# A change to a kernel

A Trainium2 kernel in raw Bass. Each change is traced through the code before it is run; then its result is given, and at the end why.

## The inputs

From the reference program:

~~~python
kernel_name = 'mk_gps_d4_gnn_r32_4ba3d9'
~~~

The reference program's inputs, by name, type and shape:

~~~text
x: float32 [3125, 256]
src: int32 [50000]
dst: int32 [50000]
edge_attr_128: float32 [50000, 128]
edge_type_2: int32 [50000]
L0_gnn_W1: float32 [256, 256]
L0_gnn_att_src1: float32 [4, 64]
L0_gnn_att_dst1: float32 [4, 64]
L0_gnn_b1: float32 [256]
L0_gnn_W2: float32 [256, 256]
L0_gnn_att_src2: float32 [4, 64]
L0_gnn_att_dst2: float32 [4, 64]
L0_gnn_b2: float32 [256]
L0_mix_Wq: float32 [256, 256]
L0_mix_bq: float32 [256]
L0_mix_Wk: float32 [256, 256]
L0_mix_bk: float32 [256]
L0_mix_Wv: float32 [256, 256]
L0_mix_bv: float32 [256]
L0_mix_Wfc: float32 [256, 256]
L0_mix_bfc: float32 [256]
L0_ffn_gate_w: float32 [256, 8]
L0_ffn_gate_b: float32 [8]
L0_ffn_W1: float32 [8, 256, 512]
L0_ffn_b1: float32 [8, 512]
L0_ffn_W2: float32 [8, 512, 256]
L0_ffn_b2: float32 [8, 256]
L1_gnn_W1: float32 [256, 256]
L1_gnn_W2: float32 [256, 256]
L1_mix_w_qkv: float32 [256, 768]
L1_mix_b_qkv: float32 [768]
L1_mix_kln_g: float32 [32]
L1_mix_kln_b: float32 [32]
L1_mix_vln_g: float32 [32]
L1_mix_vln_b: float32 [32]
L1_mix_w1: float32 [256, 256]
L1_mix_b1: float32 [256]
L1_mix_w2: float32 [256, 256]
L1_mix_b2: float32 [256]
L1_ffn_gate_w: float32 [256, 8]
L1_ffn_gate_b: float32 [8]
L1_ffn_w1: float32 [8, 256, 1024]
L1_ffn_b1: float32 [8, 1024]
L1_ffn_w2: float32 [8, 1024, 256]
L1_ffn_b2: float32 [8, 256]
L2_gnn_Wn: float32 [256, 256]
L2_gnn_bn: float32 [256]
L2_gnn_We: float32 [256, 128]
L2_gnn_be: float32 [256]
L2_gnn_attn: float32 [1, 1, 256]
L2_mix_W_qkv: float32 [256, 384]
L2_mix_W_out: float32 [128, 256]
L2_mix_b_out: float32 [256]
L2_ffn_gate_w: float32 [256, 16]
L2_ffn_gate_b: float32 [16]
L2_ffn_w1: float32 [16, 256, 512]
L2_ffn_b1: float32 [16, 512]
L2_ffn_w2: float32 [16, 512, 256]
L2_ffn_b2: float32 [16, 256]
L2_ffn_gamma: float32 [256]
L2_ffn_beta: float32 [256]
L3_gnn_Wk: float32 [2, 256, 256]
L3_gnn_Wq: float32 [2, 256, 256]
L3_gnn_Wv: float32 [2, 256, 256]
L3_gnn_Wa: float32 [2, 256, 256]
L3_gnn_Watt: float32 [2, 32, 2, 8, 8]
L3_gnn_Wmsg: float32 [2, 32, 2, 8, 8]
L3_gnn_pri: float32 [2, 32, 2]
L3_gnn_skip: float32 [2]
L3_mix_w_qkv: float32 [1536, 256]
L3_mix_w_out: float32 [256, 512]
L3_mix_b_out: float32 [256]
L3_ffn_router_w: float32 [8, 256]
L3_ffn_w1: float32 [8, 256, 256]
L3_ffn_b1: float32 [8, 256]
L3_ffn_w2: float32 [8, 256, 256]
L3_ffn_b2: float32 [8, 256]
~~~

## The kernel

This version passes the check below. Parts that the changes do not touch are left out, as marked.

~~~python
from contextlib import ExitStack
import concourse.bass as bass
from concourse import mybir
F32 = mybir.dt.float32
BF16 = mybir.dt.bfloat16
I32 = mybir.dt.int32
U32 = mybir.dt.uint32
ALU = mybir.AluOpType
ACT = mybir.ActivationFunctionType
AX = mybir.AxisListType
N, D, E = 3125, 256, 50000
P = 125
# ... lines 13 to 34 left out
def piped(eng, count, stages, unroll=4):
    first = -(-(max(lag for lag, _ in stages) + unroll) // unroll) * unroll
# ... lines 37 to 56 left out
        self.core, self.nc, self.name = core, core.nc, name
# ... lines 58 to 71 left out
    def psum(self, name, shape, dt=F32):
        return self.ctx.enter_context(self.nc.psum_tensor(f"{self.name}_{name}", shape, dt))
    def sem(self, name):
        self.sems.append(self.nc.alloc_semaphore(f"{self.name}_{name}"))
        return self.sems[-1]
# ... lines 77 to 79 left out
    core.ident = keep.sb("ident", [128, 128])
    core.ones = keep.sb("ones", [128, 128])
    core.tri = keep.sb("tri", [128, 128])
    core.low = keep.sb("low", [128, 128])
    core.iota = keep.sb("iota", [128, 128])
    core.iotap = keep.sb("iotap", [128, 1])
    core.minusp = keep.sb("minusp", [128, 1])
# ... lines 87 to 102 left out
def sort_edges(core, keep):
    ins = core.ins
    core.e_src = keep.sb("e_src", [128, TE], I32)
    core.e_srct = keep.sb("e_srct", [128, TE], I32)
    core.e_row = keep.sb("e_row", [128, TE])
    core.e_minusrow = keep.sb("e_minusrow", [128, TE])
    core.e_loc = keep.sb("e_loc", [128, TE])
    core.e_first = keep.sb("e_first", [128, TE])
    core.t_dst = keep.sb("t_dst", [104, 4])
    core.t_open = keep.sb("t_open", [104, 4])
    core.e_ee = keep.sb("e_ee", [128, TE])
    core.e_blk = keep.sb("e_blk", [1, TE], I32)
    core.locrow = core.dram("locrow", (TE * 128,))
    core.locrow16 = core.dram("locrow16", (TE * 128,), BF16)
    core.resets = core.dram("resets", (2, TE, 128))
    core.chain = core.dram("chain", (3, 2 * TE))
# ... lines 119 to 128 left out
    with Phase(core, "prep") as keep2:
        dstc = keep2.sb("dst", [128, EC])
# ... lines 131 to 153 left out
        with Phase(core, "digits") as ph:
# ... lines 155 to 176 left out
            def _(sp):
                for dst, src in ((si, "src"), (di, "dst"), (ti, "edge_type_2")):
                    sp.dma_start(dst[:, 0:WHOLE], ins[src][0:128 * WHOLE].rearrange("(p t) -> p t", p=128)).then_inc(loaded, 16)
                sp.dma_start(web[:, :, 0:128], ins["L2_gnn_We"].rearrange("(k p) c -> p k c", p=128)).then_inc(loaded, 16)
                with core.nc.allow_non_contiguous_dma(reason="two short columns"):
# ... lines 182 to 184 left out
                    for dst, src in ((si, "src"), (di, "dst"), (ti, "edge_type_2")):
                        sp.dma_start(dst[0:LEFT, WHOLE:WHOLE + 1], ins[src][128 * WHOLE:E].rearrange("(p o) -> p o", o=1)).then_inc(loaded, 16)
                sp.wait_ge(rows_out, 2)
                for i, rows in enumerate((dstrows, lorows)):
                    sp.dma_start(rows.rearrange("(j r) p -> r j p", r=RC), rowsb[:, i, :, :]).then_inc(stored, 16)
# ... lines 190 to 211 left out
            def _(act):
                for i in range(2):
                    act.wait_ge(turned, i + 1)
                    act.copy(rowsb[:, i, :, :], pt[:, :, :]).then_inc(rows_out, 1)
# ... lines 216 to 455 left out
    with Phase(core, "cols") as ph:
        R, J = 104, 4
# ... lines 458 to 463 left out
        first = ph.sb("first", [R, J, 128])
# ... lines 465 to 475 left out
        loaded, cols, turned, rows, stored, windows = (ph.sem("loaded"), ph.sem("cols"), ph.sem("turned"), ph.sem("rows"),
# ... lines 477 to 480 left out
        def _(sp):
            sp.dma_start(rc[:, :, :], recs.rearrange("(p t) w -> p t w", p=128)[:, 0:TE, :]).then_inc(loaded, 16)
            sp.wait_ge(rows, 1)
# ... lines 484 to 520 left out
        def _(v):
# ... lines 522 to 531 left out
            v.sem_inc(rows, 1)
            v.wait_ge(windows, 48)
            here, before, after = (win[:, i, :, :] for i in range(3))
# ... lines 535 to 586 left out
def edge_pass(core, name, kind, H, CT, acc, refs, crow, table, idx, look=None, early=None):
    nc = core.nc
    NCH, R, HT = TE // CT, CT * H, CT // 2
# ... lines 590 to 597 left out
    with Phase(core, name) as ph:
# ... lines 599 to 608 left out
        rows = ph.psum("rows", [R, 512])
# ... lines 610 to 626 left out
        s_hot, s_found, s_prod, s_raw, s_rows, s_top, s_back, s_x, s_ex, s_msg, s_here, s_out, s_staged, s_added = (
            ph.sem(n) for n in ("hot", "found", "prod", "raw", "rows", "top", "back", "x", "ex", "msg", "here", "out", "staged", "added"))
# ... lines 629 to 682 left out
        def _(pe):
# ... lines 684 to 708 left out
            def turn(k, b):
# ... lines 710 to 712 left out
                pe.transpose(rows[:, 0:128], raw[:, b % 2, :, :].rearrange("p t h -> p (t h)"), core.ident[:, :]).then_inc(s_rows, 1)
            def turn_back(k, b):
                pe.wait_ge(s_top, k + 1)
                if later(k, 1):
                    pe.wait_ge(s_x, k)
                pe.nop(nofuse=True)
                pe.transpose(back[:, 0:R], top[:, b % 2, :], core.ident[0:R, 0:R]).then_inc(s_back, 1)
# ... lines 720 to 739 left out
        def _(act):
# ... lines 741 to 752 left out
            def exponent(k, b):
                act.wait_ge(s_x, k + 1)
                to = ex[:, b % 2, :].unsqueeze(2) if kind == "ee" else g[:, b, :, X:X + H]
                act.activation(to, x[:, b % 2, :, :], ACT.Exp).then_inc(s_ex, 1)
            def take(h):
                def body(k, b):
# ... lines 759 to 763 left out
                    for t in range(h * HT, h * HT + HT):
                        act.wait_ge(s_out, CT * k + t + 1)
                        act.copy(stage[lo:P + 1, b % 2, t, :], out[lo:P + 1, t % 4, 0:WO]).then_inc(s_staged, 1)
# ... lines 767 to 776 left out
        def _(v):
# ... lines 778 to 793 left out
            def score(k, b):
                v.wait_ge(s_g[b], every(k, b, NB, 16 * CT))
                if later(k):
                    v.wait_ge(s_back, k - 1)
                    v.wait_ge(s_x, k - 1)
# ... lines 799 to 846 left out
            def less(k, b):
# ... lines 848 to 852 left out
                v.tensor_tensor(x[:, b % 2, :, :], raw[:, b % 2, :, :], backv, ALU.subtract).then_inc(s_x, 1)
# ... lines 854 to 882 left out
def edge_join(core, name, H, CT, acc, refs, crow, tops):
    NCH, R, J = TE // CT, CT * H, 4
    WA = D + 2 * H
    WC = WA + (H + 1 if tops else 0)
    with Phase(core, name) as ph:
# ... lines 888 to 892 left out
        part = ph.sb("part", [104, J, WC])
# ... lines 894 to 904 left out
        def _(sp):
            for i in range(3):
                sp.dma_start(rule[:, i, :], core.chain[i, :].partition_broadcast(H)).then_inc(loaded, 16)
            for j in range(J):
                sp.dma_start(part[:, j, 0:D + H], crow[104 * j:104 * j + 104, :]).then_inc(parts_in, 16)
# ... lines 910 to 989 left out
def move(core, name, pairs):
    with Phase(core, name) as ph:
# ... lines 992 to 994 left out
        def _(sp):
            with core.nc.allow_non_contiguous_dma(reason="short rows"):
                for dst, src in pairs:
                    sp.dma_start(dst, src).then_inc(moved, 16)
# ... lines 999 to 1017 left out
def normalize(core, name, src, dst, G=1, gain=None):
    C = src.shape[2]
    W = C // G
    with Phase(core, name) as ph:
# ... lines 1022 to 1072 left out
        def _(act):
            for i in range(NT // TQ if G > 1 else 0):
# ... lines 1075 to 1077 left out
                act.activation(sq[:, i % 2, :, :], dst[:, i * TQ:(i + 1) * TQ, :], ACT.Square).then_inc(squared, 1)
            act.wait_ge(var, 1)
            act.activation(sd[:, :], ve[:, :], ACT.Sqrt).then_inc(root, 1)
def project(core, name, src, w, M, use, bias=None, table=None):
    mode, dst = use
    cuts = [(c, min(c + 512, M)) for c in range(0, M, 512)]
    with Phase(core, name) as ph:
        rows = ph.sb("rows", [P, 4, D])
# ... lines 1086 to 1088 left out
        if mode == "pass":
            dst = ph.sb("passing", [P, 4, M])
        s_stored = [ph.sem(f"stored{b}") for b in range(4)]
        s_rows, s_turn, s_xt, s_mm, s_used = ph.sem("rows"), ph.sem("turned"), ph.sem("xt"), ph.sem("mm"), ph.sem("used")
# ... lines 1093 to 1095 left out
        def _(pe):
            def turn(t, b):
                pe.wait_ge(s_rows, t + 1)
                if later(t):
                    pe.wait_ge(s_xt, t - 1)
# ... lines 1101 to 1103 left out
            def multiply(t, b):
                pe.wait_ge(s_xt, t + 1)
# ... lines 1106 to 1110 left out
                mm.then_inc(s_mm, 1)
            piped(pe, NT, [(0, turn), (2, multiply)])
        @block.scalar
        def _(act):
            def lay(t, b):
                act.wait_ge(s_turn, t + 1)
                if later(t, 4):
                    act.wait_ge(s_mm, t - 3)
                act.copy(xt[:, b, :, :], ptv[:, b % 2, :, :]).then_inc(s_xt, 1)
            each(act, NT, lay, 4, peel=True)
        @block.vector
        def _(v):
            def stage(t, b):
                if later(t, 4):
                    v.wait_ge(s_turn, t - 3)
                v.tensor_copy(rows[:, b, :], src[:, bass.ds(t, 1), 0:D].rearrange("p o c -> p (o c)")).then_inc(s_rows, 1)
# ... lines 1127 to 1129 left out
            def take(t, b):
                v.wait_ge(s_mm, t + 1)
# ... lines 1132 to 1135 left out
                for i, (c, d) in enumerate(cuts):
# ... lines 1137 to 1140 left out
                    elif bias is not None:
# ... lines 1142 to 1144 left out
                if len(cuts) > 1:
# ... lines 1146 to 1150 left out
        if table is not None:
            @block.sync
            def _(sp):
                def store(t, b):
                    sp.wait_ge(s_used, t + 1)
                    if mode == "pass":
                        rows_out, to = dst[:, b, :].rearrange("p (k c) -> p k c", k=table.shape[1]), table[bass.ds(t * P, P), :, :]
                    else:
                        rows_out, to = dst[:, bass.ds(t, 1), 0:table.shape[1]].rearrange("p o c -> p (o c)"), table[bass.ds(t * P, P), :]
# ... lines 1160 to 1164 left out
def weights(core, ph, name, M, *srcs):
    w = ph.sb(name, [128, 2, M])
# ... lines 1167 to 1173 left out
def rowvec(core, ph, name, M, *srcs, parts=1):
    r = ph.sb(name, [parts, M])
# ... lines 1176 to 1202 left out
def gat(core, name, g, th, x=None, onward=None):
# ... lines 1204 to 1211 left out
def gat_tail(core, name, H, acc, g, x, onward):
    a_s, a_d = g[:, :, D:D + H], g[:, :, D + H:D + 2 * H]
    den, top = acc[:, :, D:D + H], acc[:, :, D + H:D + 2 * H]
    HC, M = D // H, D + 2 * H
    with Phase(core, name) as ph:
# ... lines 1217 to 1222 left out
        if onward is not None:
# ... lines 1224 to 1227 left out
            s_turn, s_xt, s_mm, s_take, s_store = (ph.sem(n) for n in ("turn", "xt", "mm", "take", "store"))
        block = ph.block()
        if onward is not None:
            @block.sync
            def _(sp):
                for t in range(NT):
                    sp.wait_ge(s_take, t + 1)
# ... lines 1235 to 1238 left out
            def _(pe):
                for i in range(NT + 1):
                    t = i
                    if t < NT:
                        pe.wait_ge(s_y, t + 1)
                        if t >= 2:
                            pe.wait_ge(s_xt, t - 1)
                        for k in range(2):
                            mm = pe.transpose(p_turn[:, t % 2, P * k:P * k + P], g[:, t, 128 * k:128 * k + 128], core.ident[0:P, 0:P])
                        mm.then_inc(s_turn, 1)
                    t = i - 1
                    if t >= 0:
                        pe.wait_ge(s_xt, t + 1)
                        if t >= 2:
                            pe.wait_ge(s_take, t - 1)
                        for k in range(2):
                            mm = pe.matmul(p_out[:, t % 2, 0:M], xt[:, t % 2, k, :], w[:, k, :], start=k == 0, stop=k == 1)
                        mm.then_inc(s_mm, 1)
        @block.scalar
        def _(act):
# ... lines 1259 to 1261 left out
            for i in range(NT + 4):
# ... lines 1263 to 1272 left out
                if onward is not None and t >= 0:
                    act.wait_ge(s_turn, t + 1)
                    if t >= 2:
                        act.wait_ge(s_mm, t - 1)
                    act.copy(xt[:, t % 2, :, :].rearrange("p k c -> p (k c)"), p_turn[:, t % 2, 0:2 * P]).then_inc(s_xt, 1)
        @block.vector
        def _(v):
# ... lines 1280 to 1307 left out
            for i in range(NT + 6):
# ... lines 1309 to 1323 left out
                if onward is not None and t >= 0:
                    v.wait_ge(s_mm, t + 1)
                    v.tensor_tensor(g[:, t, 0:M], p_out[:, t % 2, 0:M], bias[:, :], ALU.add).then_inc(s_take, 1)
            v.drain()
def gram(core, name, kv, K, left, right, out, sums=None):
    C = K // 128
    W = kv.shape[2]
    with Phase(core, name) as ph:
# ... lines 1332 to 1334 left out
        s_st, s_mm, s_all = ph.sem("st"), ph.sem("mm"), ph.sem("all")
        block = ph.block()
        @block.tensor
        def _(pe):
            def product(t, b):
                pe.wait_ge(s_st, t + 1)
                first, end = isinstance(t, int) and t == 0, isinstance(t, int) and t == NT - 1
                for c in range(C):
                    mm = pe.matmul(acc[:, 128 * c:128 * c + 128], st[:, b, left + 128 * c:left + 128 * c + 128],
                                   st[:, b, right + 128 * c:right + 128 * c + 128], start=first and c == 0,
                                   stop=end and c == C - 1, skip_group_check=True)
                if sums is not None:
                    mm = pe.matmul(ones[:, 0:1], st[:, b, right:right + 128], core.ones[0:P, 0:1], start=first, stop=end)
                mm.then_inc(s_mm, 1)
            each(pe, NT, product, 4, peel=True)
        @block.vector
        def _(v):
            def take(t, b):
                if later(t, 4):
                    v.wait_ge(s_mm, t - 3)
                v.tensor_copy(st[:, b, :], kv[:, bass.ds(t, 1), :].rearrange("p o c -> p (o c)")).then_inc(s_st, 1)
            each(v, NT, take, 4, peel=True)
            v.wait_ge(s_mm, NT)
# ... lines 1358 to 1361 left out
def normed_gram(core, name, src, w, K, W, g):
    C, G, Y = K // 128, 2 * K // W, 6
    cuts = [(c, c + 512) for c in range(0, 2 * K, 512)]
    with Phase(core, name) as ph:
# ... lines 1366 to 1372 left out
        kv = ph.psum("kv", [P, 2, len(cuts), 512])
        acc = ph.psum("acc", [128, 512])
        s_w, s_turn, s_xt, s_mm, s_y, s_sq, s_ve, s_sd, s_ln, s_gram = (
# ... lines 1376 to 1378 left out
        def _(pe):
            for i in range(NT + 5):
                t = i
                if t < NT:
                    if t >= 2:
                        pe.wait_ge(s_xt, t - 1)
                    for k in range(2):
                        mm = pe.transpose(pt[:, t % 2, P * k:P * k + P], src[:, t, 128 * k:128 * k + 128], core.ident[0:P, 0:P])
                    mm.then_inc(s_turn, 1)
                t = i - 1
                if 0 <= t < NT:
                    if t == 0:
                        pe.wait_ge(s_w, 1)
                    pe.wait_ge(s_xt, t + 1)
                    if t >= 2:
                        pe.wait_ge(s_y, t - 1)
                    for n, (c, d) in enumerate(cuts):
                        for k in range(2):
                            mm = pe.matmul(kv[:, t % 2, n, :], xt[:, t % 2, k, :], w[:, k, c:d], start=k == 0, stop=k == 1)
                    mm.then_inc(s_mm, 1)
# ... lines 1399 to 1406 left out
        def _(act):
            for i in range(NT + 3):
                t = i
                if t < NT:
                    act.wait_ge(s_turn, t + 1)
                    if t >= 2:
                        act.wait_ge(s_mm, t - 1)
                    act.copy(xt[:, t % 2, :, :].rearrange("p k c -> p (k c)"), pt[:, t % 2, 0:2 * P]).then_inc(s_xt, 1)
                t = i - 1
                if 0 <= t < NT:
                    act.wait_ge(s_mm, t + 1)
                    if t >= Y:
                        act.wait_ge(s_gram, t - Y + 1)
                    for n, (c, d) in enumerate(cuts):
                        act.copy(y[:, t % Y, c:d], kv[:, t % 2, n, :])
# ... lines 1422 to 1470 left out
def chain(core, name, steps):
    with Phase(core, name) as ph:
        acc = ph.psum("acc", [128, 512])
        mm_s, out_s = ph.sem("mm"), ph.sem("out")
# ... lines 1475 to 1485 left out
        def _(v):
            for i, (to, col, terms, add) in enumerate(steps):
# ... lines 1488 to 1491 left out
                elif col is not None:
# ... lines 1493 to 1497 left out
def column_softmax(core, name, kv, W):
    with Phase(core, name) as ph:
        top = ph.sb("top", [P, W])
        one = ph.sb("one", [W, 1])
        wide = ph.sb("wide", [W, P])
# ... lines 1503 to 1508 left out
        def _(pe):
            pe.wait_ge(s_v, 1)
            pe.transpose(pa[0:W, 0:P], top[:, :], core.ident[0:P, 0:P]).then_inc(s_p, 1)
            pe.wait_ge(s_v, 2)
            pe.transpose(pb[0:P, 0:W], wide[:, :], core.ident[0:W, 0:W]).then_inc(s_p, 1)
        @block.vector
        def _(v):
# ... lines 1516 to 1519 left out
            v.tensor_scalar(wide[:, :], core.ones[0:W, 0:P], one[:, :], None, ALU.mult).then_inc(s_v, 1)
# ... lines 1521 to 1526 left out
def linear_mix(core, hold, name, src, K, W, scale, kv_w, q_t, out_w, kv_b=None, q_b=None, out_b=None, prepare=None, sums=False, normed=False):
    C = K // 128
    a, cvec = hold
    with Phase(core, f"{name}_kvs") as pk:
# ... lines 1531 to 1552 left out
        else:
            with Phase(core, f"{name}_kv") as pv:
                kv = pv.sb("kv", [P, NT, 2 * K])
                with Phase(core, f"{name}_w") as pw:
                    w = weights(core, pw, "w", 2 * K, kv_w)
                    b = rowvec(core, pw, "b", 2 * K, *kv_b, parts=P) if kv_b is not None else None
                    project(core, f"{name}_project", src, w, 2 * K, ("copy", kv), bias=b)
# ... lines 1560 to 1585 left out
def renew(core, name, x, xn, mix=None, part=None, fetch=None, norm=True, onward=None, keep=None, out=None, square=None, beside=None):
    wide = onward is not None
    M = onward["M"] if wide else 0
    twin = onward.get("beside", False) if wide else False
    cuts = [(0, onward["passing"]), (onward["passing"], M)] if twin else [(c, min(c + 512, M)) for c in range(0, M, 512)]
    loads = onward["loads"] if wide else []
    bias = onward.get("bias") if wide else None
    table = onward.get("table") if wide else None
    kept_xt = onward.get("xt") if wide else None
# ... lines 1595 to 1601 stand in the diff
    TOP = fetch["TOP"] if fetch else 0
    NB = 8
    with Phase(core, name) as ph:
        st = ph.sb("st", [P, 2, NT, 6])
        mv = ph.sb("mv", [P, 2, NT, 2])
        sd = ph.sb("sd", [P, 2, NT])
        eps = ph.sb("eps", [P, 1])
        s_eps, s_load, s_x, s_var, s_sd, s_xn = (ph.sem(n) for n in ("eps", "load", "x", "var", "sd", "xn"))
        s_turn, s_xt, s_mm, s_take, s_out = (ph.sem(n) for n in ("turn", "xt", "mm", "take", "out"))
        s_of = s_xn if norm else s_x
        s_half, s_even, s_shift = ph.sem("half"), ph.sem("even"), ph.sem("shift")
        if part:
            HH = part["H"]
            s_back = [ph.sem(f"back{b}") for b in range(4)]
            back = ph.sb("back", [P, 4, D]) if part.get("back") is not None else None
        if mix:
# ... lines 1618 to 1624 stand in the diff
        s_store = [ph.sem(f"store{b}") for b in range(4)] if table is not None else []
        if fetch:
            y = ph.sb("y", [P, NB, TOP, D])
            s_in = [ph.sem(f"in{b}") for b in range(NB)]
        if gain is not None:
            s_gain, s_var0, s_sd0 = ph.sem("gain"), ph.sem("var0"), ph.sem("sd0")
        if finite:
            odd = ph.sb("odd", [P, 3, D], I32)
# ... lines 1633 to 1640 stand in the diff
            s_square = ph.sem("square")
        block = ph.block()
        def xt_of(t):
            return xt1[:, t, :, :] if kept_xt is not None else xt1[:, t % 2, :, :]
        @block.sync
        def _(sp):
            with core.nc.allow_non_contiguous_dma(reason="short rows"):
# ... lines 1648 to 1654 left out
            for i in range(NT + 5):
                t = i
                if t < NT and part and back is not None:
                    if t >= 4:
                        sp.wait_ge(s_x, t - 3)
                    sp.dma_start(back[0:PA, t % 4, :], part["back"][P * t:P * t + PA, :]).then_inc(s_back[t % 4], 16)
                    sp.dma_start(back[PA:P, t % 4, :], part["back"][P * t + PA:P * t + P, :]).then_inc(s_back[t % 4], 16)
                if t < NT and out is not None:
                    sp.wait_ge(s_x, t + 1)
# ... lines 1664 to 1670 left out
                if t >= 0 and table is not None:
                    sp.wait_ge(s_take, t + 1)
                    if passing > 512:
                        sp.wait_ge(s_half, t + 1)
                    made = rows[:, t % 4, :] if passing else dst[:, t, 0:table.shape[1]]
# ... lines 1676 to 1682 left out
        if fetch:
            @block.gpsimd
            def _(gp):
                for t in range(NT):
                    if t >= NB:
                        gp.wait_ge(s_x, t - NB + 1)
                    for k in range(TOP):
                        gp.indirect_dma_start(y[:, t % NB, k, :], None, fetch["ty"],
                                              bass.IndirectOffsetOnAxis(ap=fetch["pos"][:, t, k:k + 1].bitcast(U32), axis=0)).then_inc(s_in[t % NB], 16)
        if mix or wide:
            @block.tensor
            def _(pe):
                for i in range(NT + 5):
                    t = i
                    if mix and t < NT:
                        if t >= B0:
                            pe.wait_ge(s_xt0, t - B0 + 1)
                        if part:
                            pe.wait_ge(s_even, t + 1)
                        for k in range(2):
                            mm = pe.transpose(pt0[:, t % B0, P * k:P * k + P], mixed[:, t, 128 * k:128 * k + 128], core.ident[0:P, 0:P])
                        mm.then_inc(s_turn0, 1)
# ... lines 1705 to 1722 stand in the diff
                                pe.matmul(p_square[:, k, 0:D], of[:, t, 128 * k:128 * k + 128], of[:, t, :],
                                          start=t == 0, stop=t == NT - 1, skip_group_check=True)
                                mm = pe.matmul(p_square[:, k, D:D + 1], of[:, t, 128 * k:128 * k + 128], core.ones[0:P, 0:1],
                                               start=False, stop=t == NT - 1, skip_group_check=True)
                            mm.then_inc(s_square, 1)
                    t = i - 5
                    if wide and t >= 0:
# ... lines 1730 to 1742 stand in the diff
            if norm:
                act.wait_ge(s_eps, 1)
            for i in range(NT + 6):
                t = i
                if mix and t < NT:
                    act.wait_ge(s_turn0, t + 1)
                    if t >= 2:
                        act.wait_ge(s_mm0, t - 1)
                    act.copy(xt0[:, t % 2, :, :].rearrange("p k c -> p (k c)"), pt0[:, t % B0, 0:2 * P]).then_inc(s_xt0, 1)
                if gain is not None and t < NT:
                    act.wait_ge(s_var0, t + 1)
                    act.activation(sd[:, 0, t:t + 1], mv[:, 0, t, 1:2], ACT.Sqrt, bias=eps[:, 0:1]).then_inc(s_sd0, 1)
                t = i - 2
                if norm and 0 <= t < NT:
                    act.wait_ge(s_var, t + 1)
                    act.activation(sd[:, 1, t:t + 1], mv[:, 1, t, 1:2], ACT.Sqrt, bias=eps[:, 0:1]).then_inc(s_sd, 1)
                t = i - 3
                if norm and 0 <= t < NT:
                    act.wait_ge(s_shift, t + 1)
                    act.activation(xn[:, t, :], x[:, t, :], ACT.Identity, bias=mv[:, 1, t, 0:1], scale=sd[:, 1, t:t + 1]).then_inc(s_xn, 1)
                t = i - 4
                if wide and 0 <= t < NT:
# ... lines 1765 to 1777 stand in the diff
        @block.vector
        def _(v):
            v.memset(eps[:, :], 1e-5)
            if finite:
                for i, val in enumerate((0.0, 1e4, -1e4)):
# ... lines 1783 to 1785 left out
            def fetched(t):
# ... lines 1787 to 1791 left out
                elif gain is not None or fetch.get("plus"):
# ... lines 1793 to 1796 left out
                if TOP == 2:
                    to = y0 if gain is not None or fetch.get("plus") else x[:, t, :]
                    ins = v.scalar_tensor_tensor(out=to, in0=y[:, t % NB, 1, :], scalar=fetch["w8"][:, t, 1:2], in1=to, op0=ALU.mult, op1=ALU.add)
                    if to is not y0:
                        ins.then_inc(s_x, 1)
# ... lines 1802 to 1814 left out
                elif TOP == 1 or fetch.get("plus"):
                    v.tensor_tensor(x[:, t, :], x[:, t, :], y0, ALU.add).then_inc(s_x, 1)
                    v.drain()
            def scaled(t):
# ... lines 1819 to 1828 left out
                v.tensor_tensor(x[:, t, :], x[:, t, :], y0, ALU.add).then_inc(s_x, 1)
                v.drain()
            if part:
                ones_of = part["acc"][:, :, D:D + HH]
                v.tensor_scalar(part["den"], ones_of, part["least"], None, ALU.max)
                v.drain()
                v.reciprocal(part["den"], part["den"])
                v.drain()
            for i in range(NT + 6):
                t = i
                if gain is not None and t < NT:
                    fetched(t)
                if part and t < NT:
                    m3 = part["acc"][:, t, 0:D].rearrange("p (h c) -> p h c", h=HH)
                    v.tensor_tensor(m3, m3, part["den"][:, t, :].unsqueeze(2).to_broadcast([P, HH, D // HH]), ALU.mult).then_inc(s_even, 1)
                t = i - 1
# ... lines 1845 to 1851 stand in the diff
                            o = v.tensor_tensor(x[:, t, :], x[:, t, :], back[:, t % 4, :], ALU.add)
                        o.then_inc(s_x, 1)
                        v.drain()
                    elif mix:
                        if cvec is not None:
# ... lines 1857 to 1863 stand in the diff
                    if gain is not None:
                        scaled(t)
                    if norm:
                        v.bn_stats(st[:, 1, t, :], x[:, t, :])
                        v.drain()
                        v.bn_aggr(mv[:, 1, t, :], st[:, 1, t, :]).then_inc(s_var, 1)
                t = i - 2
                if norm and 0 <= t < NT:
                    v.wait_ge(s_sd, t + 1)
                    v.reciprocal(sd[:, 1, t:t + 1], sd[:, 1, t:t + 1])
                    v.drain()
                    v.scalar_tensor_tensor(out=mv[:, 1, t, 0:1], in0=mv[:, 1, t, 0:1], scalar=-1.0, in1=sd[:, 1, t:t + 1],
# ... lines 1876 to 1882 stand in the diff
                        if t >= 4:
                            v.wait_ge(s_store[t % 4], 32 * (t // 4))
# ... lines 1885 to 1892 stand in the diff
                            o = v.tensor_tensor(dst[:, t, c:d], out1[:, t % B1, n, 0:d - c], bias[:, c:d], ALU.add)
                        else:
                            o = v.tensor_copy(dst[:, t, c:d], out1[:, t % B1, n, 0:d - c])
                    if len(cuts) > 1 or passing:
                        v.drain()
                        v.sem_inc(s_take, 1)
                    else:
                        o.then_inc(s_take, 1)
# ... lines 1901 to 1910 left out
def moe(core, name, settle, fetch, TOP, NE, F, gate_w, gate_b, w1, b1, w2, b2, func, weigh, capacity=None, making=None):
    nc, ins = core.nc, core.ins
    TT = (TOP * N + 127 * NE) // 128
# ... lines 1914 to 1916 left out
    with Phase(core, name) as ph:
# ... lines 1918 to 1922 left out
        with Phase(core, f"{name}_route") as pr:
# ... lines 1924 to 1929 left out
            before = pr.sb("before", [P, NE, NT + 1])
# ... lines 1931 to 1944 left out
            with Phase(core, f"{name}_gate") as pg:
# ... lines 1946 to 1950 left out
                settle(onward={"w": gw, "M": NE, "bias": gb, "dst": lg, "loads": loads}, keep=(tx, s_tx))
# ... lines 1952 to 1965 left out
            def choose(v):
# ... lines 1967 to 2001 left out
                v.tensor_tensor_scan(before[:, :, :].rearrange("p e t -> p (e t)"), going[:, :, :].rearrange("p e t -> p (e t)"),
# ... lines 2003 to 2014 left out
            with Phase(core, f"{name}_rank") as pk:
                pa = pk.psum("pa", [P, 512])
                pb = pk.psum("pb", [P, 512])
                s_mm, s_io = pk.sem("mm"), pk.sem("io")
# ... lines 2019 to 2025 left out
                def _(pe):
                    pe.matmul(pa[:, 0:NT * NE], core.tri[0:P, 0:P], ohs[:, :, :].rearrange("p t e -> p (t e)"), start=True, stop=False)
                    pe.matmul(pa[:, 0:NT * NE].rearrange("p (t e) -> p t e", e=NE), core.ones[0:P, 0:P], before[:, :, 0:NT].rearrange("p e t -> p t e"), start=False, stop=True)
                    pe.matmul(pb[:, 0:NE], core.ones[0:P, 0:P], before[:, :, NT], start=True, stop=True).then_inc(s_mm, 1)
                @block.vector
                def _(v):
                    v.wait_ge(s_mm, 1)
# ... lines 2033 to 2074 left out
            with Phase(core, f"{name}_invert") as pk:
# ... lines 2076 to 2080 left out
                part = pk.sb("part", [128, 2, TT])
                p_tok = pk.psum("tok", [128, 512])
                s_hot, s_mm, s_high, s_rowed = pk.sem("hot"), pk.sem("mm"), pk.sem("high"), pk.sem("rowed")
# ... lines 2084 to 2100 left out
                def _(pe):
# ... lines 2102 to 2109 left out
                    mm.then_inc(s_mm, 1)
# ... lines 2111 to 2113 left out
                def _(v):
# ... lines 2115 to 2127 left out
                    v.wait_ge(s_mm, 1)
                    v.tensor_copy(part[:, :, :].rearrange("p w s -> p (w s)"), p_tok[:, 0:2 * TT])
                    v.drain()
                    v.scalar_tensor_tensor(out=tok[:, :], in0=part[:, 0, :], scalar=float(P), in1=part[:, 1, :], op0=ALU.mult, op1=ALU.add)
                    v.drain()
        with Phase(core, f"{name}_experts") as pe_:
# ... lines 2134 to 2144 left out
            s_turn, s_xt, s_up, s_ht, s_down, s_y = (pe_.sem("turn"), pe_.sem("xt"), pe_.sem("up"),
                                                           pe_.sem("ht"), pe_.sem("down"), pe_.sem("y"))
            s_b2 = pe_.sem("b2")
            s_x = [pe_.sem(f"x{b}") for b in range(4)]
# ... lines 2149 to 2164 left out
            def _(gp):
                def gather(t, b):
                    if later(t, 4):
                        gp.wait_ge(s_turn, t - 3)
                    gp.indirect_dma_start(xg[:, b, :], None, tx, bass.IndirectOffsetOnAxis(ap=tok[:, t:t + 1].bitcast(U32), axis=0)
                                          ).then_inc(s_x[b], 16)
# ... lines 2171 to 2174 left out
            def _(pe):
                def turn(t, b):
                    pe.wait_ge(s_x[b], 16 * (t // 4 + 1) if isinstance(t, int) else 4 * (t - b + 4))
                    if later(t):
                        pe.wait_ge(s_xt, t - 1)
                    for k in range(2):
                        mm = pe.transpose(px[:, b % 2, 128 * k:128 * k + 128], xg[:, b, 128 * k:128 * k + 128], core.ident[:, :])
                    mm.then_inc(s_turn, 1)
                def up(t, b):
                    w_in(pe, t, b)
                    pe.wait_ge(s_xt, t + 1)
# ... lines 2186 to 2201 left out
            def _(v):
                def lay(t, b):
# ... lines 2204 to 2206 left out
                    v.tensor_copy(xt[:, b % 2, :, :].rearrange("p k c -> p (k c)"), px[:, b % 2, 0:256]).then_inc(s_xt, 1)
# ... lines 2208 to 2235 left out
def squared_mix(core, name, hold, square, wkv, bkv, wqo, bq, bo, W, scale, s_in):
    a, cvec = hold
    with Phase(core, name) as ph:
# ... lines 2239 to 2251 left out
        s_row, s_rows, s_t, s_ts, s_g, s_gs, s_m, s_ms, s_a = (
            ph.sem(n) for n in ("row", "rows", "t", "ts", "g", "gs", "m", "ms", "a"))
# ... lines 2254 to 2256 left out
        def _(pe):
            pe.wait_ge(s_in, 112)
            for j in range(2):
                pe.matmul(p_row[:, 0, 128 * j:128 * j + 128], square[:, j, D:D + 1], core.ident[:, :], start=True, stop=True, skip_group_check=True)
# ... lines 2261 to 2315 left out
def layer0(core, hold, x, xn, s_first):
    ins = core.ins
    with Phase(core, "l0") as ph:
# ... lines 2319 to 2322 left out
        with Phase(core, "l0_mixer") as pm:
# ... lines 2324 to 2330 left out
            with Phase(core, "l0_folds") as pf:
# ... lines 2332 to 2358 left out
                def _(v):
# ... lines 2360 to 2374 left out
                    v.wait_ge(s_first, 32)
# ... lines 2376 to 2378 left out
        after = core.dram("l0_gat2_th", (N, D + 4))
# ... lines 2380 to 2418 left out
def layer1(core, x, xn, o):
# ... lines 2420 to 2422 left out
    with Phase(core, "l1_edges") as pe_:
# ... lines 2424 to 2442 left out
        s_o, s_ret, s_up, s_ht, s_down, s_x = (pe_.sem(n) for n in ("o", "ret", "up", "ht", "down", "x"))
# ... lines 2444 to 2458 left out
        def _(pe):
            for i in range(NG + 2):
# ... lines 2461 to 2506 left out
                if i - 3 in out_at:
                    t = out_at[i - 3]
                    pe.wait_ge(s_ht, t + 1)
                    if t:
                        pe.wait_ge(s_x, t)
# ... lines 2512 to 2537 left out
        def _(v):
# ... lines 2539 to 2552 left out
            for i in range(NG + 2):
# ... lines 2554 to 2606 left out
                if i - 4 in out_at:
                    t = out_at[i - 4]
                    v.wait_ge(s_down, t + 1)
                    v.tensor_tensor(x[:, t, :], x[:, t, :], side[0:P, 3, 0:D], ALU.add).then_inc(s_x, 1)
# ... lines 2611 to 2647 left out
def soft_mix(core, ph, hold, kv, x, scale, q_t, out_w, out_b):
# ... lines 2649 to 2652 left out
    wide = ph.sb("mx_wide", [W, P])
# ... lines 2654 to 2663 left out
    s_in, s_bias, s_half, s_mask = ph.sem("mx_in"), ph.sem("mx_bias"), ph.sem("mx_half"), ph.sem("mx_mask")
    s_top, s_turned, s_wide, s_back, s_less, s_exp = (ph.sem(f"mx_{n}") for n in ("top", "turned", "wide", "back", "less", "exp"))
# ... lines 2666 to 2670 left out
    def on_pool(gp):
        B = W // 32
        gp.memset(half[:, :], scale).then_inc(s_half, 1)
        gp.wait_ge(s_half, 1)
        gp.affine_select(out=gr[:, :].rearrange("p (b w) -> p b w", b=B), in_=half[:, :].rearrange("p (b w) -> p b w", b=B),
                         compare_op=ALU.is_ge, fill=0.0, base=0, pattern=[[-32, B], [0, 32]], channel_multiplier=1).then_inc(s_half, 1)
        gp.wait_ge(s_half, 2)
        gp.affine_select(out=mask[:, :].rearrange("p (b w) -> p b w", b=B), in_=gr[:, :].rearrange("p (b w) -> p b w", b=B),
                         compare_op=ALU.is_ge, fill=0.0, base=31, pattern=[[32, B], [0, 32]], channel_multiplier=-1).then_inc(s_mask, 1)
    def on_tensor(pe):
        pe.wait_ge(s_top, 1)
        pe.transpose(pa[0:W, 0:P], top[:, :], core.ident[0:P, 0:P]).then_inc(s_turned, 1)
        pe.wait_ge(s_wide, 1)
        pe.transpose(pb[0:P, 0:W], wide[:, :], core.ident[0:W, 0:W]).then_inc(s_back, 1)
# ... lines 2685 to 2697 left out
    def on_act(act):
# ... lines 2699 to 2701 left out
        act.copy(a[:, :, :], pb[:, :].rearrange("p (i d) -> p i d", i=2)).then_inc(s_a, 1)
    def on_vector_first(v):
# ... lines 2704 to 2707 left out
        v.tensor_scalar(wide[:, :], core.ones[0:W, 0:P], one[:, :], None, ALU.mult).then_inc(s_wide, 1)
# ... lines 2709 to 2744 left out
def layer2_ffn(core, settle, fetch, making=None):
# ... lines 2746 to 2751 left out
def open_layer3(core, hold, brief):
# ... lines 2753 to 2759 left out
    wide = brief.sb("wide", [128, 2, 2, 128])
# ... lines 2761 to 2766 left out
    s_in, s_wide, s_edge, s_mask, s_hot, s_pcol, s_pcols, s_bd, s_scaled, s_mm, s_out = (
        brief.sem(n) for n in ("in", "wide", "edge", "mask", "hot", "pcol", "pcols", "bd", "scaled", "mm", "out"))
# ... lines 2769 to 2778 left out
    def on_pool(gp):
        gp.affine_select(out=hot[:, :].rearrange("h (b w) -> h b w", w=8), in_=core.ones[0:16, :].rearrange("h (b w) -> h b w", w=8),
                         compare_op=ALU.is_equal, fill=0.0, base=0, pattern=[[-1, 16], [0, 8]], channel_multiplier=1).then_inc(s_hot, 1)
        for i, scale in enumerate((8.0 ** -0.5, 1.0)):
            gp.memset(wide[:, i, 0, :], scale).then_inc(s_wide, 1)
# ... lines 2784 to 2803 left out
    def on_tensor(pe, p_prod):
        for n in range(8):
# ... lines 2806 to 2815 left out
            mm.then_inc(s_mm, 1)
# ... lines 2817 to 2823 left out
    def on_act_last(act, p_prod):
# ... lines 2825 to 2831 left out
        for n in range(8):
            act.wait_ge(s_mm, n + 1)
            act.copy(w[n // 4][:, n // 2 % 2, 512 * (n % 2):512 * (n % 2) + 512], p_prod[:, n % 4, :]).then_inc(s_out, 1)
# ... lines 2835 to 2838 left out
def hgt(core, name, l, x, xn, o):
    H, CT = 32, 4
    table, crow = o["table"][l], core.dram(f"{name}_crow", (TE, D + H))
    with Phase(core, name) as ph:
# ... lines 2843 to 2847 left out
        part = {"acc": acc, "H": H, "den": best[:, :, :], "least": 1e-30, "old": xn if l == 0 else x, "rest": o["alpha"][0:P, l, 1:2],
# ... lines 2849 to 2862 left out
def build(nc, ins, out, layers=LAYERS, x_in=None):
    core = Core(nc, ins, out)
    last = len(layers)
    with Phase(core, "keep") as keep:
# ... lines 2867 to 2869 left out
        s_first = keep.sem("first")
        with Phase(core, "x_in") as p0:
            block = p0.block()
            @block.sync
            def _(sp):
                sp.dma_start(x[0:PA, :, :], nodes(ins["x"])[0:PA, :, :]).then_inc(s_first, 16)
                sp.dma_start(x[PA:P, :, :], nodes(ins["x"])[PA:P, :, :]).then_inc(s_first, 16)
# ... lines 2877 to 2972 left out
~~~

## The check

Each version is built for the chip and then run in the instruction-level simulator with its race detector on. The run must end, and the outputs must be finite and agree with the reference within bounds. A version can fail by a data race, a semaphore race, a deadlock, NaN or inf, wrong values, a read of memory that it has not written, or a refusal by the build. The simulator fills memory that was never written with NaN and refuses most reads of bytes that still belong to an earlier tile.

## Change 1, to the kernel above

~~~diff
--- before.py
+++ after.py
@@ -1595,7 +1595,8 @@
     passing = onward.get("passing", 0) if wide else 0
     of, s_of = xn if norm else x, None
     mixed = part["acc"] if part else xn
-    B0, B1 = (1, 1) if part and wide else (2, 2)
+    shared = part is not None and wide
+    B0, B1 = 1 if shared else 2, 2
     last_on_vector = onward.get("last") if wide else None
     gain = fetch.get("gain") if fetch else None
     finite = fetch.get("finite") if fetch else False
@@ -1618,7 +1619,7 @@
             a, cvec = mix
             xt0 = ph.sb("xt0", [128, 2, 2, P])
             pt0 = ph.psum("pt0", [128, B0, 512])
-            out0 = ph.psum("out0", [P, 2, 512])
+            out0 = ph.psum("out0", [P, B0, 512])
             s_turn0, s_xt0, s_mm0 = ph.sem("turn0"), ph.sem("xt0"), ph.sem("mm0")
         if passing:
             rows = ph.sb("rows", [P, 4, passing])
@@ -1633,8 +1634,12 @@
             lims = ph.sb("lims", [P, 3])
         if wide:
             xt1 = kept_xt if kept_xt is not None else ph.sb("xt1", [128, 2, 2, P])
-            pt1 = ph.psum("pt1", [128, 2, 512])
-            out1 = ph.psum("out1", [P, B1, len(cuts), 512])
+            pt1 = ph.psum("pt1", [128, B0, 512])
+            out1 = ph.psum("out1", [P, 1, 5, 512] if shared else [P, B1, len(cuts), 512])
+            s_cut = [ph.sem(f"cut{n}") for n in range(2)] if shared else []
+            s_first = ph.sem("first") if shared else None
+            def made_in(t, n, c):
+                return out1[:, 0, (len(cuts) * t + n) % 5, 0:c] if shared else out1[:, t % B1, n, 0:c]
             w, dst = onward["w"], onward["dst"]
         if square is not None:
             p_square = ph.psum("p_square", [128, 2, 512])
@@ -1705,18 +1710,18 @@
                     t = i - 1
                     if mix and 0 <= t < NT:
                         pe.wait_ge(s_xt0, t + 1)
-                        if t >= 2:
-                            pe.wait_ge(s_x, t - 1)
+                        if t >= B0:
+                            pe.wait_ge(s_x, t - B0 + 1)
                         for k in range(2):
-                            mm = pe.matmul(out0[:, t % 2, 0:D], xt0[:, t % 2, k, :], a[:, k, :], start=k == 0, stop=k == 1)
+                            mm = pe.matmul(out0[:, t % B0, 0:D], xt0[:, t % 2, k, :], a[:, k, :], start=k == 0, stop=k == 1)
                         mm.then_inc(s_mm0, 1)
                     t = i - 4
                     if wide and 0 <= t < NT:
                         pe.wait_ge(s_of, t + 1)
-                        if t >= 2:
-                            pe.wait_ge(s_xt, t - 1)
+                        if t >= B0:
+                            pe.wait_ge(s_xt, t - B0 + 1)
                         for k in range(2):
-                            mm = pe.transpose(pt1[:, t % 2, P * k:P * k + P], of[:, t, 128 * k:128 * k + 128], core.ident[0:P, 0:P])
+                            mm = pe.transpose(pt1[:, t % B0, P * k:P * k + P], of[:, t, 128 * k:128 * k + 128], core.ident[0:P, 0:P])
                         mm.then_inc(s_turn, 1)
                         if square is not None:
                             for k in range(2):
@@ -1730,13 +1735,18 @@
                         if t == 0 and loads:
                             pe.wait_ge(s_load, 16 * len(loads))
                         pe.wait_ge(s_xt, t + 1)
-                        if t >= B1:
+                        if t >= B1 and not shared:
                             pe.wait_ge(s_take, t - B1 + 1)
                             if passing > 512 or twin:
                                 pe.wait_ge(s_half, t - B1 + 1)
                         for n, (c, d) in enumerate(cuts):
+                            if shared and len(cuts) * t + n >= 5:
+                                before, cut = divmod(len(cuts) * t + n - 5, len(cuts))
+                                pe.wait_ge((s_first, s_half, s_take)[cut], before + 1)
                             for k in range(2):
-                                mm = pe.matmul(out1[:, t % B1, n, 0:d - c], xt_of(t)[:, k, :], w[:, k, c:d], start=k == 0, stop=k == 1)
+                                mm = pe.matmul(made_in(t, n, d - c), xt_of(t)[:, k, :], w[:, k, c:d], start=k == 0, stop=k == 1)
+                            if shared and n < 2:
+                                mm.then_inc(s_cut[n], 1)
                         mm.then_inc(s_mm, 1)
         @block.scalar
         def _(act):
@@ -1765,13 +1775,13 @@
                     act.wait_ge(s_turn, t + 1)
                     if t >= 2 and kept_xt is None:
                         act.wait_ge(s_mm, t - 1)
-                    act.copy(xt_of(t).rearrange("p k c -> p (k c)"), pt1[:, t % 2, 0:2 * P]).then_inc(s_xt, 1)
+                    act.copy(xt_of(t).rearrange("p k c -> p (k c)"), pt1[:, t % B0, 0:2 * P]).then_inc(s_xt, 1)
                 t = i - 6
                 if passing > 512 and t >= 0:
-                    act.wait_ge(s_mm, t + 1)
+                    act.wait_ge(s_cut[1] if shared else s_mm, t + 1)
                     if t >= 4:
                         act.wait_ge(s_store[t % 4], 32 * (t // 4))
-                    act.copy(rows[:, t % 4, 512:passing], out1[:, t % B1, 1, 0:passing - 512]).then_inc(s_half, 1)
+                    act.copy(rows[:, t % 4, 512:passing], made_in(t, 1, passing - 512)).then_inc(s_half, 1)
                 if twin and t >= 0:
                     act.wait_ge(s_mm, t + 1)
                     act.copy(dst[:, t, 0:M - passing], out1[:, t % B1, 1, 0:M - passing]).then_inc(s_half, 1)
@@ -1845,7 +1855,7 @@
                 if 0 <= t < NT:
                     if part:
                         v.wait_ge(s_mm0, t + 1)
-                        o = v.scalar_tensor_tensor(out=x[:, t, :], in0=part["old"][:, t, :], scalar=part["rest"], in1=out0[:, t % 2, 0:D], op0=ALU.mult, op1=ALU.add)
+                        o = v.scalar_tensor_tensor(out=x[:, t, :], in0=part["old"][:, t, :], scalar=part["rest"], in1=out0[:, t % B0, 0:D], op0=ALU.mult, op1=ALU.add)
                         if back is not None:
                             v.wait_ge(s_back[t % 4], 32 * (t // 4 + 1))
                             v.drain()
@@ -1857,7 +1867,7 @@
                             v.tensor_tensor(x[:, t, :], x[:, t, :], cvec[:, :], ALU.add)
                         v.wait_ge(s_mm0, t + 1)
                         v.drain()
-                        v.tensor_tensor(x[:, t, :], x[:, t, :], out0[:, t % 2, 0:D], ALU.add).then_inc(s_x, 1)
+                        v.tensor_tensor(x[:, t, :], x[:, t, :], out0[:, t % B0, 0:D], ALU.add).then_inc(s_x, 1)
                         v.drain()
                     if fetch and gain is None:
                         fetched(t)
@@ -1876,7 +1886,7 @@
                                            op0=ALU.mult, op1=ALU.mult).then_inc(s_shift, 1)
                 t = i - 6
                 if wide and t >= 0:
-                    v.wait_ge(s_mm, t + 1)
+                    v.wait_ge(s_cut[0] if shared else s_mm, t + 1)
                     if t == 0 and loads:
                         v.wait_ge(s_load, 16 * len(loads))
                     if passing:
@@ -1885,8 +1895,12 @@
                         if twin:
                             v.tensor_tensor(rows[:, t % 4, :], out1[:, t % B1, 0, 0:passing], bias[:, 0:passing], ALU.add)
                         else:
-                            v.tensor_copy(rows[:, t % 4, 0:min(passing, 512)], out1[:, t % B1, 0, 0:min(passing, 512)])
-                    if passing and not twin:
+                            o = v.tensor_copy(rows[:, t % 4, 0:min(passing, 512)], made_in(t, 0, min(passing, 512)))
+                    if shared:
+                        o.then_inc(s_first, 1)
+                        v.wait_ge(s_mm, t + 1)
+                        o = v.tensor_copy(dst[:, t, :], made_in(t, 2, M - passing))
+                    elif passing and not twin:
                         o = v.tensor_copy(dst[:, t, :], out1[:, t % B1, passing // 512, passing % 512:passing % 512 + M - passing])
                     for n, (c, d) in enumerate(cuts if not passing else []):
                         if bias is not None:
~~~

### Trace

1. Hunks in order.
 - Head of `renew`: adds `shared`. B0 is 1 when shared, else 2. B1 becomes 2 always (it was 1 for part and wide).
 - `out0` goes from 2 slots to B0.
 - `pt1` goes to B0 slots. `out1` becomes a ring of 5 banks when shared. New: `s_cut[0..1]`, `s_first`, `made_in`.
 - PE: waits for `out0` and `pt1` use B0. The per-tile wait on `out1` becomes a per-cut wait; `s_cut` is raised after cuts 0 and 1.
 - ACT: reads `pt1[t % B0]`; copies cut 1 after `s_cut[1]`.
 - DVE: reads `out0[t % B0]`. The first cut is copied after `s_cut[0]` with `s_first`, then comes the `s_mm` wait and the copy of cut 2 into `dst`.

2. Parsing of `B0, B1 = 1 if shared else 2, 2`: the tuple is (1 if shared else 2), 2. Non-shared calls keep (2, 2), the old values, and all their slots and waits reduce to the old forms (`t - 2 + 1 = t - 1`).

3. PSUM space, shared. The new branch names cut 2 and a three-entry wait tuple, so it needs three cuts. The shared caller's `onward` is in left-out lines. `w[n // 4]` in `open_layer3` is filled over 1024 columns, which suits `passing` = 1024 plus a narrower own part: cuts (0,512), (512,1024), (1024,M). Before: pt0 1 + out0 2 + pt1 2 + out1 3 = 8 banks. After: 1 + 1 + 1 + 5 = 8 banks, or 16 KiB per partition, exactly full and equal to the former total. Each `[.., 512]` fp32 slot is one 2 KiB bank, so no matmul crosses banks. Space closes on that arithmetic.

4. `out0` with one slot. PE before tile t waits `s_x >= t`, so tile t-1 was read. In the part branch `s_x` rides on `o`. With `back`, `o` is the second add, issued after `v.drain()`, so the `scalar_tensor_tensor` that read `out0` is done. Without `back` it is that instruction itself. Tile 1 waits for 1, tile 24 for 24. Could it hang? PE trip i runs tile i-1 and needs x of tile i-2, made in DVE trip i-1 from `s_mm0 >= i-1`, raised in PE trip i-1. There is no cycle; in main trips the earlier `s_even >= i+1` wait already places DVE in trip i.

5. `pt1` with one slot. PE transposes tile t=i-4 after `s_xt >= t`, the copy of tile t-1. ACT makes that copy in trip i-1 (`t = i - 4` there gives i-5). It needs `s_turn >= i-4` from PE trip i-1, and `s_mm >= i-6`, tile i-7, from PE trip i-2. With `norm`, before that copy, ACT trip i-1 needs `s_var` of tile i-3 and `s_shift` of tile i-4. DVE then makes both no later than trip i-1, without anything from PE trip i. At i=5, tile 1 waits for `s_xt >= 1`; ACT trip 4 supplies it. At i=28, tile 24 waits for 24, supplied by ACT trip 27. No cycle appears.

6. The ring. Cut g = 3t+n sits in bank g % 5, and its last occupant is g-5.
 - t=0: g 0,1,2, banks 0,1,2, no wait.
 - t=1: g 3,4, banks 3,4, no wait. g=5, bank 0: divmod(0,3) = (0,0), so `s_first >= 1`.
 - t=2: g=6, bank 1: (0,1), `s_half >= 1`. g=7, bank 2: (0,2), `s_take >= 1`. g=8, bank 3: (1,0), `s_first >= 2`.
 - t=24: g=72: 67 gives (22,1), `s_half >= 23`. g=73: 68 gives (22,2), `s_take >= 23`. g=74: 69 gives (23,0), `s_first >= 24`.

 Each wait names the reader of the cut that last held the bank. `s_first` rides on DVE's copy of cut 0, `s_half` on ACT's copy of cut 1, and `s_take` comes by `sem_inc` after `v.drain()`, hence after the cut 2 copy. All are completion signals, so neither an overwrite nor a bank conflict is open.

7. Readers against writers. DVE waits `s_cut[0] >= t+1`, raised by the k=1 matmul of cut 0; ACT waits `s_cut[1] >= t+1` likewise; cut 2 is read after `s_mm >= t+1`. The Trainium skill, TensorE page, says matmuls complete in program order, so the k=0 matmul is covered too. While DVE reads bank 3t % 5, PE fills other banks of the ring. Each cut opens with `start=k == 0` in its own bank, so clearing written-bits there cannot disturb another open sum.

8. Does the tighter wait on n=2 deadlock? PE trip i, tile T=i-5, waits `s_first >= T`, the copy of tile i-6, which DVE does in its trip i. Before it, DVE needs:
 - `s_mm0 >= i`, raised earlier in this same PE trip;
 - with `norm`, `s_sd >= i-1`, from ACT trip i, whose `s_turn0 >= i+1` also came earlier in this PE trip;
 - `s_cut[0]` of tile i-6, from PE trip i-1;
 - the store of tile i-10, whose `s_take` and `s_half` lie in earlier trips.

 None sits behind the stalled matmul. On n=0 the need is ACT trip i-1, on n=1 DVE trip i-1. ACT trip i-1 copies cut 1 of tile i-7, finished in PE trip i-2. At i=6: DVE trip 6 copies tile 0, made in PE trip 5. At i=29, DVE trip 29 copies tile 23, made in PE trip 28. All advance.

9. The removed tile waits on `s_take` and `s_half` guarded only `out1`. `xt1[t % 2]` is still guarded by ACT's `s_mm >= t-1`, raised after all three cuts. `rows[t % 4]` keeps its `s_store` waits on both engines. These protections are intact.

10. Double increments and names. With three cuts, `n < 2` and the trailing `mm.then_inc(s_mm, 1)` hit different instructions. On DVE, `o` carries `s_first`, then is rebound, and the `passing` path raises `s_take` by `sem_inc`, never `o.then_inc` again. `o` is bound in the non-twin branch. The new semaphores each have one incrementing engine, and `first`, `cut0`, `cut1` do not repeat another name printed in `renew`.

11. Destination of cut 2: the old slice `passing // 512 = 2, passing % 512 = 0` equals `made_in(t, 2, M - passing)`. It holds for 1024. The PSUM-to-SBUF copy is legal on DVE.

12. No fault was found. The riskiest access is the matmul into bank 0 for g=5 while tile 0 is still being consumed; `pe.wait_ge((s_first, s_half, s_take)[cut], before + 1)` closes it. What remains open is the unprinted shared caller: other cut counts would break cut 2. The forecast is a pass.

Verdict before the run: it passes the check (chance of passing: 88 in 100).

### Result

The version passed the check. It also gave the right result on a Trainium2 chip.

## Why change 1 passed

A near version failed with a data race:

~~~text
PsumBankConflict: PSUM bank conflict (core 0): Activation READ(l3_hgt0_out_pt0) and the earlier PE WRITE(l3_hgt0_out_pt0) both use PSUM bank 0, partitions 0-31, and nothing orders them: the earlier instruction is PE instruction #9947 and engine Activation is only synchronized with PE instructions through #9945.
Prior Instruction I-46578 :  PE Matmult out=[dt.float32@l3_hgt0_out_pt0_set+381:[[512, 128], [1, 125]]] in=[dt.float32@keep_ident_set:[[128, 125], [1, 125]], dt.float32@l3_hgt0_acc_set+416:[[7200, 125], [1, 128]]] start_tensor_calc=True stop_tensor_calc=True is_transpose=True tile_size=(128, 128) tile_position=(0, 0)  update:S[l3_hgt0_out_turn0]++1
[cut]
~~~

From that version to this one (the hunks that bear on the fault; 4 others are left out):

~~~diff
--- before.py
+++ after.py
@@ -1597,5 +1597,5 @@
     mixed = part["acc"] if part else xn
     shared = part is not None and wide
-    B1 = 2
+    B0, B1 = 1 if shared else 2, 2
     last_on_vector = onward.get("last") if wide else None
     gain = fetch.get("gain") if fetch else None
@@ -1619,6 +1619,6 @@
             a, cvec = mix
             xt0 = ph.sb("xt0", [128, 2, 2, P])
-            pt0 = ph.psum("pt0", [128, 2, 256 if shared else 512])
-            out0 = ph.psum("out0", [P, 2, 256 if shared else 512])
+            pt0 = ph.psum("pt0", [128, B0, 512])
+            out0 = ph.psum("out0", [P, B0, 512])
             s_turn0, s_xt0, s_mm0 = ph.sem("turn0"), ph.sem("xt0"), ph.sem("mm0")
         if passing:
@@ -1701,26 +1701,26 @@
                     t = i
                     if mix and t < NT:
-                        if t >= 2:
-                            pe.wait_ge(s_xt0, t - 1)
+                        if t >= B0:
+                            pe.wait_ge(s_xt0, t - B0 + 1)
                         if part:
                             pe.wait_ge(s_even, t + 1)
                         for k in range(2):
-                            mm = pe.transpose(pt0[:, t % 2, P * k:P * k + P], mixed[:, t, 128 * k:128 * k + 128], core.ident[0:P, 0:P])
+                            mm = pe.transpose(pt0[:, t % B0, P * k:P * k + P], mixed[:, t, 128 * k:128 * k + 128], core.ident[0:P, 0:P])
                         mm.then_inc(s_turn0, 1)
                     t = i - 1
                     if mix and 0 <= t < NT:
                         pe.wait_ge(s_xt0, t + 1)
-                        if t >= 2:
-                            pe.wait_ge(s_x, t - 1)
+                        if t >= B0:
+                            pe.wait_ge(s_x, t - B0 + 1)
                         for k in range(2):
-                            mm = pe.matmul(out0[:, t % 2, 0:D], xt0[:, t % 2, k, :], a[:, k, :], start=k == 0, stop=k == 1)
+                            mm = pe.matmul(out0[:, t % B0, 0:D], xt0[:, t % 2, k, :], a[:, k, :], start=k == 0, stop=k == 1)
                         mm.then_inc(s_mm0, 1)
                     t = i - 4
                     if wide and 0 <= t < NT:
                         pe.wait_ge(s_of, t + 1)
-                        if t >= 2:
-                            pe.wait_ge(s_xt, t - 1)
+                        if t >= B0:
+                            pe.wait_ge(s_xt, t - B0 + 1)
                         for k in range(2):
-                            mm = pe.transpose(pt1[:, t % 2, P * k:P * k + P], of[:, t, 128 * k:128 * k + 128], core.ident[0:P, 0:P])
+                            mm = pe.transpose(pt1[:, t % B0, P * k:P * k + P], of[:, t, 128 * k:128 * k + 128], core.ident[0:P, 0:P])
                         mm.then_inc(s_turn, 1)
                         if square is not None:
@@ -1759,5 +1759,5 @@
                     if t >= 2:
                         act.wait_ge(s_mm0, t - 1)
-                    act.copy(xt0[:, t % 2, :, :].rearrange("p k c -> p (k c)"), pt0[:, t % 2, 0:2 * P]).then_inc(s_xt0, 1)
+                    act.copy(xt0[:, t % 2, :, :].rearrange("p k c -> p (k c)"), pt0[:, t % B0, 0:2 * P]).then_inc(s_xt0, 1)
                 if gain is not None and t < NT:
                     act.wait_ge(s_var0, t + 1)
~~~

The easiest place to break was the set of PSUM banks where PE writes one tile while another engine reads its neighbour. The near version declared `pt0 = ph.psum("pt0", [128, 2, 256 if shared else 512])`. Two slots of 256 fp32 words fill one 2 KiB bank, yet PE waited for ACT's copies only with `if t >= 2: pe.wait_ge(s_xt0, t - 1)`. Tile 1 had no such wait.

The message fits this. The write at offset 381 = 256 + 125 is slot 1, k = 1. The input offset 416 = 288 + 128 is tile 1 of `acc`. The Activation read, likely tile 0's `act.copy`, was ordered only through #9945, so #9947 in the same bank 0 was unordered. Disjoint columns do not help: the message and the Trainium skill's PSUM page both judge by bank and quadrant.

Here `B0` is 1 when shared, each slot is a full 512-word bank, and `pe.wait_ge(s_xt0, t - B0 + 1)` makes tile 1 wait for one finished copy. `out0` and `pt1` get the same form through `s_x` and `s_xt`. The freed banks feed the five-bank `out1` ring: 1 + 1 + 1 + 5 = 8. There, `pe.wait_ge((s_first, s_half, s_take)[cut], before + 1)` waits for the reader of cut g - 5.

The trace in hindsight. The forecast was right. Steps 3 to 6 decided it: one full bank per slot, then each wait tied to the last reader. Recounted: 8 banks; g = 5 waits `s_first >= 1`; g = 74 waits `s_first >= 24`. 

Step 3 inferred three cuts from the new branch and `passing` = 1024 from `w[n // 4]`, since the shared caller is left out; the pass gives no sign against it. The trace did not walk the `pt0` handshake, the pair that raced in the near version. Its declaration and wait are unchanged here, with `B0` still 1 when shared. The run settles the doubt of a deadlock from the per-cut waits, and the chip gave the right result too.

To carry over. When PSUM buffers are shrunk to make room, check whether two slots now fall in one 2 KiB bank. If they do, and the slots share a quadrant, the write of one slot and another engine's read of the other must be ordered, although their columns are disjoint.
